# A change to a kernel

A Trainium2 kernel in Tile for eight cores. Each change is traced through the code before it is run; then its result is given, and at the end why.

## The inputs

From the reference program:

~~~python
kernel_name = 'mk_conv_attn_hybrid_d2_conv_nhwc128_r2_4745e6'
~~~

The reference program's inputs, by name, type and shape, before any split over the cores:

~~~text
x: bfloat16 [8, 32, 32, 64]
L0_conv_kernel: bfloat16 [3, 3, 64, 64]
L0_conv_bias: bfloat16 [64]
L0_conv_offset_w: bfloat16 [3, 3, 64, 18]
L0_conv_offset_b: bfloat16 [18]
L1_attn_Wq: bfloat16 [64, 64]
L1_attn_bq: bfloat16 [64]
L1_attn_Wk: bfloat16 [64, 64]
L1_attn_bk: bfloat16 [64]
L1_attn_Wv: bfloat16 [64, 64]
L1_attn_bv: bfloat16 [64]
L1_ffn_gate_w: bfloat16 [32, 64]
L1_ffn_gate_b: bfloat16 [32]
L1_ffn_weight1: bfloat16 [32, 65, 256]
L1_ffn_weight2: bfloat16 [32, 257, 64]
~~~

## The kernel

This version passes the check below.

~~~python
import contextlib
import numpy as np
import ml_dtypes
from concourse import bass, mybir
from concourse.libnrt import PhysicalAddress
from concourse.replica_groups import get_dma_mask_from_physical, logical_to_physical_core_id
ACT = mybir.ActivationFunctionType
ALU = mybir.AluOpType
AX = mybir.AxisListType
BF = mybir.dt.bfloat16
F32 = mybir.dt.float32
I32 = mybir.dt.int32
NA, NX = 6, 19
NPIX = NA * NX
NR = NA + NX
G1 = 18 + 4 * NR
G0 = 5 * NR
GW = 248
NT = 8
def input_shard_spec():
    return {"x": (("core_a", "core_b", "hbm"), None, None, None)}
def _tap_row(k):
    return 18 + NR * (k - 5) if k >= 5 else NR * k
def _consts():
    bf = ml_dtypes.bfloat16
    p = np.arange(128)
    maskq = np.where(p[None, :] > p[:, None], -1e12, 0.0)
    same = (p[None, :] % 32 == p[:, None] % 32).astype(np.float32)
    masks = np.concatenate([maskq, maskq.T, same], axis=1).astype(np.float32).astype(bf)
    sel = np.zeros((128, 9, 128), np.float32)
    coord = np.zeros((128, GW + 1024), np.float32)
    for o in range(18):
        coord[32 + o, o] = 1.0
    for k in range(9):
        r0 = _tap_row(k)
        kx = k % 3
        col0 = r0 if k >= 5 else G1 + r0
        for a in range(NA):
            sel[r0 + a, k, a * NX:(a + 1) * NX] = 1.0
            coord[0, col0 + a] = 2 - a
            coord[1, col0 + a] = 1.0
            coord[32 + 2 * k, col0 + a] = 1.0
        for xi in range(NX):
            sel[r0 + NA + xi, k, xi:NPIX:NX] = 1.0
            coord[0, col0 + NA + xi] = kx - 1 - xi
            coord[2, col0 + NA + xi] = 1.0
            coord[32 + 2 * k + 1, col0 + NA + xi] = 1.0
    pos = np.arange(1024)
    h, w = pos // 32, pos % 32
    coord[0, GW:] = 1.0
    coord[1, GW:] = h % 2
    coord[2, GW:] = np.where(w < 16, w, w - 13)
    coord[32:50, GW:] = 1.0
    return masks, sel.reshape(128, -1).astype(bf), coord.astype(bf)
REACH = 2.0
def _general_consts():
    p = np.arange(128)
    pos = np.arange(1024)
    hw = np.stack([pos // 32, pos % 32]).astype(np.float32)
    pick = np.zeros((64, 18, 128), np.float32)
    for r in range(18):
        pick[r, r] = 1.0
        pick[32 + r % 2, r] = 1.0
    base = np.zeros((128, 9, 9), np.float32)
    for k in range(9):
        for t in range(8):
            base[:, k, t] = k // 3 - 1 - (4 * t + p // 32)
        base[:, k, 8] = k % 3 - 1 - p % 32
    return hw, pick.reshape(64, -1), base.reshape(128, -1)
def _general_deform(tc, nc, t1, x_tok, gp, rep, crd, ones, cbias, kernel):
    PE, DVE, SC, GP, SY = nc.tensor, nc.vector, nc.scalar, nc.gpsimd, nc.sync
    d_hw, d_pick, d_base = (nc.inline_tensor(c, name=n) for c, n in zip(_general_consts(), ("c_hw", "c_pick", "c_base")))
    kf = kernel.rearrange("y x c f -> (y x) c f")
    with tc.tile_pool(name="gsb", bufs=1) as gb, tc.tile_pool(name="gwk", bufs=2) as gw, tc.psum_pool(name="gps", bufs=1) as gs:
        offs = gb.tile([64, 1024], F32, name="g_offs")
        DVE.memset(offs[:], 0.0)
        SY.dma_start(out=offs[32:34, :], in_=d_hw[:, :])
        zero = gb.tile([128, 512], BF, name="g_zero")
        DVE.memset(zero[:], 0.0)
        gn = gb.tile([64, 32, 32], BF, name="g_gn")
        DVE.tensor_copy(gn[:], gp[0:64, 3:35, 1:33])
        gnf = gn[:].rearrange("c h w -> c (h w)")
        for hf in range(2):
            D = gs.tile([128, 512], F32, name="g_D", tag="d0", bufs=2)
            r0 = 3 + 16 * hf
            PE.matmul(D[:], lhsT=crd[:, 0:128], rhs=crd[:, GW + 512 * hf:GW + 512 * hf + 512], start=True, stop=False)
            for ch in range(6):
                ky, xo = ch % 3, (0 if ch < 3 else 2)
                PE.matmul(D[:], lhsT=rep[:, ch, 0:128], rhs=gp[:, r0 + ky - 1:r0 + ky + 15, xo:xo + 32], start=False, stop=(ch == 5))
            DVE.tensor_copy(offs[0:18, hf * 512:(hf + 1) * 512], D[0:18, :])
        acc = gs.tile([128, NT, 64], F32, name="g_acc", tag="a", bufs=1)
        PE.matmul(acc[:], lhsT=ones[:, 0:128], rhs=cbias[:].unsqueeze(1).to_broadcast([128, NT, 64]), start=True, stop=True)
        DVE.tensor_add(t1[:], acc[:], x_tok[:, :, 0, :])
        with tc.For_i(0, 9, 1) as k:
            pick = gb.tile([64, 2, 128], F32, name="g_pick")
            SY.dma_start(out=pick[:].rearrange("r a n -> r (a n)"), in_=d_pick[:, bass.ds(k * 256, 256)])
            base = gb.tile([128, 9], F32, name="g_base")
            SY.dma_start(out=base[:], in_=d_base[:, bass.ds(k * 9, 9)])
            wk = gb.tile([64, 64], BF, name="g_wk")
            SY.dma_start(out=wk[:].unsqueeze(1), in_=kf[bass.ds(k, 1)].rearrange("k c f -> c k f"))
            def hat(D, bias, name):
                h = gw.tile([128, 512], F32, name=name)
                SC.activation(h[:], D[:], ACT.Abs, bias=bias)
                DVE.tensor_scalar(h[:], h[:], 1.0, 1.0, op0=ALU.min, op1=ALU.subtract)
                return h
            yp = gs.tile([128, NT, 64], F32, name="g_yp", tag="y", bufs=1)
            for t in range(NT):
                PE.matmul(yp[:, t, :], lhsT=gnf[:, t * 128:(t + 1) * 128], rhs=wk[:], start=True, stop=True)
            Y = gb.tile([128, NT, 64], BF, name="g_Y")
            DVE.tensor_copy(Y[:], yp[:])
            ac = gs.tile([128, NT, 64], F32, name="g_ac", tag="a", bufs=1)
            PE.matmul(ac[:], lhsT=zero[:, 0:128], rhs=zero[:], start=True, stop=False)
            for hf in range(2):
                Dd = []
                for a in range(2):
                    D = gs.tile([128, 512], F32, name=f"g_D{a}", tag=f"d{a}", bufs=2)
                    PE.matmul(D[:], lhsT=pick[:, a, :], rhs=offs[:, hf * 512:(hf + 1) * 512], start=True, stop=True)
                    Dd.append(D)
                hx = hat(Dd[1], base[:, 8:9], "g_hx")
                for t in range(NT):
                    hy = hat(Dd[0], base[:, t:t + 1], "g_hy")
                    Sg = gw.tile([128, 512], BF, name="g_S")
                    DVE.tensor_mul(Sg[:], hy[:], hx[:])
                    for j in range(4):
                        PE.matmul(ac[:, 4 * hf + j, :], lhsT=Sg[:, j * 128:(j + 1) * 128], rhs=Y[:, t, :], start=False,
                                  stop=(hf == 1 and t == NT - 1 and j == 3))
            DVE.tensor_add(t1[:], t1[:], ac[:])
def kernel(tc, ins, outs):
    nc = tc.nc
    PE, DVE, SC, GP, SY = nc.tensor, nc.vector, nc.scalar, nc.gpsimd, nc.sync
    masks, sel, coord = _consts()
    d_mask = nc.inline_tensor(masks, name="c_mask")
    d_sel = nc.inline_tensor(sel, name="c_sel")
    d_coord = nc.inline_tensor(coord, name="c_coord")
    out = outs[0][:]
    ins = {k: v[:] for k, v in ins.items()}
    with tc.tile_pool(name="sb", bufs=1) as sb, tc.tile_pool(name="wk", bufs=3) as wk:
        SC.preload_act_table_set("natural_log_exp_and_others")
        x_tok = sb.tile([128, NT, 2, 64], BF, name="x_tok")
        xs = ins["x"].rearrange("b h w c -> (b h w) c").rearrange("(j p) c -> p j c", p=128)
        SY.dma_start(out=x_tok[:, 0:4, 0, :], in_=xs[:, 0:4])
        SC.dma_start(out=x_tok[:, 4:8, 0, :], in_=xs[:, 4:8])
        ow = sb.tile([128, 6, 18], BF, name="ow")
        off_w = ins["L0_conv_offset_w"]
        SY.dma_start(out=ow[0:64, 0:3, :], in_=off_w[:, 0].rearrange("y c o -> c y o"))
        SY.dma_start(out=ow[64:128, 0:3, :], in_=off_w[:, 1].rearrange("y c o -> c y o"))
        SY.dma_start(out=ow[0:64, 3:6, :], in_=off_w[:, 2].rearrange("y c o -> c y o"))
        ident = sb.tile([128, 128], BF, name="ident")
        GP.memset(ident[:], 1.0)
        GP.affine_select(ident[:], ident[:], pattern=[[-1, 128]], compare_op=ALU.is_equal, fill=0.0, base=0, channel_multiplier=1)
        ident = ident[:]
        obr = sb.tile([64, 1], BF, name="obr")
        GP.dma_start(out=obr[32:50, :], in_=ins["L0_conv_offset_b"].unsqueeze(1))
        crd = sb.tile([128, GW + 1024], BF, name="crd")
        GP.dma_start(out=crd[:], in_=d_coord[:, :])
        prt = sb.tile([64, 2, 32, 2], F32, name="prt")
        GP.memset(prt[:], 1.0 / 2048)
        GP.affine_select(prt[:], prt[:], pattern=[[0, 2], [-2, 32], [0, 2]], compare_op=ALU.is_ge, fill=0.0, base=0, channel_multiplier=1)
        GP.affine_select(prt[:], prt[:], pattern=[[0, 2], [2, 32], [0, 2]], compare_op=ALU.is_ge, fill=0.0, base=1, channel_multiplier=-1)
        selt = sb.tile([128, 9, 128], BF, name="selt")
        SY.dma_start(out=selt[:], in_=d_sel[:, :].rearrange("p (k n) -> p k n", k=9))
        ones = sb.tile([128, 512], BF, name="ones")
        DVE.memset(ones[:], 1.0)
        nones = sb.tile([128, 128], BF, name="nones")
        DVE.memset(nones[:], -1.0)
        eps = sb.tile([128, 1], F32, name="eps")
        DVE.memset(eps[:], 1e-5)
        rep = sb.tile([128, 6, GW], BF, name="rep")
        DVE.memset(rep[64:128, 3:6, :], 0.0)
        DVE.memset(rep[:, :, G1 + G0:], 0.0)
        gp = sb.tile([128, 38, 34], BF, name="gp")
        DVE.memset(gp[:], 0.0)
        w2 = sb.tile([128, 2, 3, 64], BF, name="w2")
        DVE.memset(w2[:], 0.0)
        cbias = sb.tile([128, 64], BF, name="cbias")
        DVE.memset(cbias[:], 0.0)
        wqkv = sb.tile([128, 3, 64], BF, name="wqkv")
        DVE.memset(wqkv[64:128], 0.0)
        gwT = sb.tile([128, 32], BF, name="gwT")
        DVE.memset(gwT[64:128], 0.0)
        ker = ins["L0_conv_kernel"]
        w01 = sb.tile([128, 3, 64], BF, name="w01")
        for hf in range(2):
            SY.dma_start(out=w01[64 * hf:64 * hf + 64], in_=ker[hf].rearrange("x c f -> c x f"))
            SY.dma_start(out=w2[64 * hf:64 * hf + 64, hf], in_=ker[2].rearrange("x c f -> c x f"))
        SY.dma_start(out=cbias[0:1, :], in_=ins["L0_conv_bias"].unsqueeze(0))
        cb = sb.tile([128, 384], BF, name="cb")
        SY.dma_start(out=cb[:], in_=d_mask[:, :])
        maskq, maskk, same = cb[:, 0:128], cb[:, 128:256], cb[:, 256:384]
        for n, (a, b) in enumerate((("L1_attn_Wq", "L1_attn_bq"), ("L1_attn_Wk", "L1_attn_bk"), ("L1_attn_Wv", "L1_attn_bv"))):
            SY.dma_start(out=wqkv[0:64, n, :], in_=ins[a])
            SY.dma_start(out=wqkv[64:65, n, :], in_=ins[b].unsqueeze(0))
        gw = sb.tile([32, 64], BF, name="gw")
        for t in range(2):
            SY.dma_start(out=gw[16 * t:16 * t + 16], in_=ins["L1_ffn_gate_w"][t::2])
        gbr = sb.tile([128, 32], BF, name="gbr")
        SY.dma_start(out=gbr[64:65, :], in_=ins["L1_ffn_gate_b"].unsqueeze(0))
        w1t = sb.tile([128, 16, 256], BF, name="w1t")
        for t in range(2):
            SY.dma_start(out=w1t[64 * t:64 * t + 64], in_=ins["L1_ffn_weight1"][t::2, 0:64].rearrange("e d h -> d e h"))
        b1 = sb.tile([32, 256], BF, name="b1")
        for t in range(2):
            SY.dma_start(out=b1[16 * t:16 * t + 16], in_=ins["L1_ffn_weight1"][t::2, 64, :])
        w2t = sb.tile([128, 2, 32, 64], BF, name="w2t")
        for ch in range(2):
            SY.dma_start(out=w2t[:, ch], in_=ins["L1_ffn_weight2"][:, ch * 128:(ch + 1) * 128, :].rearrange("e p o -> p e o"))
        b2 = sb.tile([32, 64], BF, name="b2")
        for t in range(2):
            SY.dma_start(out=b2[16 * t:16 * t + 16], in_=ins["L1_ffn_weight2"][t::2, 256, :])
        def replicate(eng, dst, src):
            P = src.shape[0]
            eng.tensor_copy(dst[:, :, 0:18], src)
            for c0, k0, nk in ((18, 5, 4), (G1, 0, 5)):
                v = dst[:, :, c0:c0 + nk * NR].rearrange("p n (k r) -> p n k r", k=nk)
                s = src[:, :, 2 * k0:2 * (k0 + nk)].rearrange("p n (k t) -> p n k t", t=2)
                eng.tensor_copy(v[:, :, :, 0:NA], s[:, :, :, 0:1].to_broadcast([P, 3, nk, NA]))
                eng.tensor_copy(v[:, :, :, NA:NR], s[:, :, :, 1:2].to_broadcast([P, 3, nk, NX]))
        replicate(GP, rep[:, 0:3], ow[:, 0:3])
        replicate(DVE, rep[0:64, 3:6], ow[0:64, 3:6])
        obf = sb.tile([64, 1], F32, name="obf")
        GP.tensor_copy(obf[32:50], obr[32:50])
        crm = GP.tensor_scalar(crd[32:50, 0:GW], crd[32:50, 0:GW], obf[32:50], None, op0=ALU.mult)
        ev = [sb.tile([128, 7, 256], BF, name=f"ev{h}") for h in range(2)]
        nT = sb.tile([128, 1024], BF, name="nT")
        n2T = sb.tile([128, 1024], BF, name="n2T")
        with tc.issue_after(crm.ins):
            for z in (nT, n2T):
                GP.memset(z[64:128, :], 0.0)
                GP.memset(z[64:65, :], 1.0)
        S = sb.tile([NPIX, 9, 1024], BF, name="S")
        win = sb.tile([128, 66, 64], BF, name="win")
        lnh = [sb.tile([128, 1024], BF, name=f"lnh{g}") for g in range(2)]
        gh = sb.tile([128, 39 * NX], BF, name="gh")
        GP.memset(gh[:, 38 * NX:], 0.0)
        t1 = sb.tile([128, NT, 64], F32, name="t1")
        far = sb.tile([18, 1024], BF, name="far")
        farb = sb.tile([128, 1], BF, name="farb")
        fari = sb.tile([1, 1], I32, name="fari")
        vaug = sb.tile([128, NT, 65], BF, name="vaug")
        t2 = sb.tile([128, NT, 64], BF, name="t2")
        t2T = sb.tile([64, 1024], BF, name="t2T")
        n1 = sb.tile([128, NT, 64], BF, name="n1")
        n2 = sb.tile([128, NT, 64], BF, name="n2")
        uT = sb.tile([128, 1024], BF, name="uT")
        Msb = sb.tile([128, 128], BF, name="Msb")
        wT = sb.tile([64, 2, 65], BF, name="wT")
        cand = sb.tile([32, 4, 8], F32, name="cand")
        samef = sb.tile([128, 128], F32, name="samef")
        onesf = sb.tile([128, 64], F32, name="onesf")
        pld = sb.tile([128, 32], BF, name="pld")
        eye2 = sb.tile([128, 64], BF, name="eye2")
        ot4 = sb.tile([128, 4, 32], BF, name="ot4")
        own = sb.tile([128, 2, 16], F32, name="own")
        Abig = sb.tile([128, 4, 256], BF, name="Abig")
        with tc.issue_after(crm.ins):
            GP.memset(vaug[:, :, 64:65], 1.0)
            GP.memset(Msb[:], 0.0)
            GP.tensor_copy(gwT[64:65, :].rearrange("p (t m) -> p t m", t=2), gbr[64:65, :].rearrange("p (m t) -> p t m", t=2))
            GP.tensor_copy(samef[:], same)
            GP.memset(onesf[:], 1.0)
            GP.memset(pld[:], 0.0)
            GP.tensor_copy(eye2[0:64], ident[0:64, 0:64])
            GP.tensor_copy(eye2[64:128], ident[64:128, 64:128])
            GP.memset(own[:], 0.0)
            for t in range(2):
                GP.memset(own[64 * t:64 * t + 64, t], 1.0)
            GP.memset(Abig[:], 0.0)
            for e in ev:
                GP.memset(e[:], 0.0)
        def rstd(dst, var):
            SC.activation(dst, var, ACT.Ln, bias=eps[:])
            SC.activation(dst, dst, ACT.Exp, scale=-0.5)
        dms = sb.tile([128, NT, 128], BF, name="dms")
        def moments(hf):
            a = 4 * hf
            mvt = wk.tile([128, 4, 2], F32, name="lnmv")
            rs = wk.tile([128, 4], F32, name="lnrs")
            sts = [wk.tile([128, 6], F32, name="lnst", bufs=4) for i in range(4)]
            for i in range(5):
                if i < 4:
                    DVE.bn_stats(sts[i][:], t1[:, a + i])
                if i:
                    DVE.bn_aggr(mvt[:, i - 1], sts[i - 1][:])
            rstd(rs[:], mvt[:, :, 1])
            return mvt, rs
        def normed(hf, mvt, rs):
            a = 4 * hf
            if hf:
                nb = wk.tile([128, 4], F32, name="lnnb")
                DVE.scalar_tensor_tensor(nb[:], mvt[:, :, 0], -1.0, rs[:], op0=ALU.mult, op1=ALU.mult)
            for i in range(4):
                if i == 1 and hf:
                    SC.activation(n1[:, a + i], t1[:, a + i], ACT.Identity, bias=nb[:, i:i + 1], scale=rs[:, i:i + 1])
                else:
                    (GP if i % 2 else DVE).tensor_scalar(n1[:, a + i], t1[:, a + i], mvt[:, i, 0:1], rs[:, i:i + 1], op0=ALU.subtract, op1=ALU.mult)
        def flip(hf, bank):
            a = 4 * hf
            tp = bank([64, 512], BF, "tp")
            for i in range(4):
                PE.transpose(tp[:, i * 128:(i + 1) * 128], n1[:, a + i], ident)
            (DVE.tensor_copy if hf else SC.copy)(nT[0:64, hf * 512:(hf + 1) * 512], tp[:])
        def queries(hf, bank):
            cs = slice(hf * 512, (hf + 1) * 512)
            up = bank([128, 512], F32, "up")
            PE.matmul(up[:], lhsT=Msb[:], rhs=nT[:, cs], start=True, stop=True)
            SC.copy(uT[:, cs], up[:])
        def values(hf, bank):
            a, b = 4 * hf, 4 * hf + 4
            vp = bank([128, 4, 64], F32, "vp")
            for i in range(4):
                PE.matmul(vp[:, i, :], lhsT=nT[:, (a + i) * 128:(a + i + 1) * 128], rhs=wqkv[:, 2, :], start=True, stop=True)
            SC.copy(vaug[:, a:b, 0:64], vp[:])
        def peak(q, bank):
            nk = q + 1
            mx = wk.tile([128, 2], F32, name="mx", bufs=5)
            for n, c in enumerate(range(0, nk, 4)):
                ce = min(c + 4, nk)
                sc = bank([128, 512], F32, "sc")
                PE.matmul(sc[:, 0:(ce - c) * 128], lhsT=uT[:, q * 128:(q + 1) * 128], rhs=nT[:, c * 128:ce * 128], start=True, stop=(q >= ce))
                if q < ce:
                    PE.matmul(sc[:, (q - c) * 128:(ce - c) * 128], lhsT=ident, rhs=maskq, start=False, stop=True)
                DVE.tensor_reduce(mx[:, n:n + 1], sc[:, 0:(ce - c) * 128], axis=AX.X, op=ALU.max)
            if nk > 4:
                DVE.tensor_max(mx[:, 0:1], mx[:, 0:1], mx[:, 1:2])
            return mx
        def diag(q, mx):
            SC.activation(dms[:, q], ident, ACT.Copy, scale=mx[:, 0:1])
        def early(bank):
            normed(0, *moments(0))
            flip(0, bank)
            queries(0, bank)
            values(0, bank)
        with tc.psum_pool(name="psA", bufs=1) as ps:
            def bank(shape, dt, name, tag="v", bufs=2):
                return ps.tile(shape, dt, name=name, tag=tag, bufs=bufs)
            def warm(n, src):
                wm = bank([128, 512], F32, "wm", "c", 1)
                for _ in range(n):
                    PE.matmul(wm[:], lhsT=ones[:, 0:128], rhs=src, start=True, stop=True)
            warm(6, ones[:])
            xsq = sb.tile([128, NT, 64], BF, name="xsq")
            for hf in range(2):
                a, b = 4 * hf, 4 * hf + 4
                SC.activation(xsq[:, a:b], x_tok[:, a:b, 0, :], ACT.Square)
                DVE.tensor_copy(x_tok[:, a:b, 1, :], x_tok[:, a:b, 0, :])
            xTa = bank([128, 12, 32], BF, "xTa", "x", 1)
            xTb = bank([128, 20, 32], BF, "xTb", "d", 2)
            sums = bank([64, 2], F32, "sums")
            for j in range(NT):
                PE.matmul(sums[:, 0:1], lhsT=x_tok[:, j, 0, :], rhs=ones[:, 0:1], start=(j == 0), stop=(j == NT - 1))
            for j in range(NT):
                sqm = PE.matmul(sums[:, 1:2], lhsT=xsq[:, j], rhs=ones[:, 0:1], start=(j == 0), stop=(j == NT - 1))
            mv = sb.tile([64, 2], F32, name="mv")
            DVE.tensor_copy(mv[:], sums[:])
            gst = bank([128, 2], F32, "gst")
            gmm = PE.matmul(gst[:], lhsT=prt[:].rearrange("p a b c -> p (a b c)"), rhs=mv[:], start=True, stop=True)
            with tc.issue_after(sqm.ins):
                warm(2, ones[:])
            for j in range(NT):
                PE.transpose(xTa[:, 4 * j:4 * j + 4] if j < 3 else xTb[:, 4 * j - 12:4 * j - 8], x_tok[:, j].rearrange("p a c -> p (a c)"), ident)
            gm = sb.tile([128, 4], F32, name="gm")
            DVE.tensor_copy(gm[:, 0:1], gst[:, 0:1])
            DVE.scalar_tensor_tensor(gm[:, 1:2], gm[:, 0:1], gm[:, 0:1], gst[:, 1:2], op0=ALU.mult, op1=ALU.subtract)
            SC.activation(gm[:, 2:3], gm[:, 1:2], ACT.Ln, bias=eps[:], scale=-1.0)
            SC.activation(gm[:, 2:3], gm[:, 2:3], ACT.Exp, scale=-0.5)
            DVE.scalar_tensor_tensor(gm[:, 3:4], gm[:, 0:1], -1.0, gm[:, 2:3], op0=ALU.mult, op1=ALU.mult)
            with tc.issue_after(gmm.ins):
                warm(7, ones[:])
            for p0, xo in ((0, 1), (64, 0)):
                pr = slice(p0, p0 + 64)
                SC.activation(gp[pr, 3:15, xo:xo + 32], xTa[pr], ACT.Identity, bias=gm[pr, 3:4], scale=gm[pr, 2:3])
                DVE.tensor_scalar(gp[pr, 15:35, xo:xo + 32], xTb[pr], gm[pr, 0:1], gm[pr, 2:3], op0=ALU.subtract, op1=ALU.mult)
            def offsets(hf):
                cs = slice(hf * 512, (hf + 1) * 512)
                for g, c0 in enumerate((G1, 0)):
                    D = bank([128, 512], F32, "D", "d", 2)
                    r0 = 3 + 16 * hf
                    PE.matmul(D[:], lhsT=crd[:, c0:c0 + 128], rhs=crd[:, GW + 512 * hf:GW + 512 * hf + 512], start=True, stop=False)
                    for ch in range(6):
                        ky = ch % 3
                        xo = 0 if ch < 3 else 2
                        PE.matmul(D[:], lhsT=rep[:, ch, c0:c0 + 128],
                                  rhs=gp[:, r0 + ky - 1:r0 + ky + 15, xo:xo + 32], start=False, stop=(ch == 5))
                    mn = wk.tile([128, 512], F32, name="mn")
                    dc = wk.tile([128, 512], F32, name="dc")
                    DVE.tensor_scalar(dc[:].bitcast(I32), D[:].bitcast(I32), 0x7FFFFFFF, None, op0=ALU.bitwise_and)
                    DVE.tensor_scalar(mn[:], dc[:], 1.0 - 2.0 ** -24, None, op0=ALU.min)
                    SC.activation(lnh[g][:, cs], mn[:], ACT.Ln, bias=1.0, scale=-1.0)
                    if g == 1:
                        GP.tensor_scalar(far[:, cs], dc[0:18, :], REACH, None, op0=ALU.is_gt)
            def windows(q0, q1):
                for q in range(q0, q1):
                    n = min(8, 33 - q * 8)
                    wp = bank([128, 8, 128], BF, "wp", "x", 1)
                    for i in range(n):
                        r = q * 8 + i
                        PE.transpose(wp[:, i, :], gh[:, r * NX:r * NX + 128], ident)
                    DVE.tensor_copy(win[:, q * 16:q * 16 + 2 * n, :].rearrange("p a b -> p (a b)"), wp[:, 0:n, :].rearrange("p a b -> p (a b)"))
            val01 = sb.tile([128, NT, 3, 128], BF, name="val01")
            val2 = sb.tile([128, 4, 3, 128], BF, name="val2")
            Sv = S[:].rearrange("q k (h w) -> q k h w", h=32)
            def sampling(hf):
                cs = slice(hf * 512, (hf + 1) * 512)
                for k in range(9):
                    L = bank([128, 512], F32, "L", "l", 2)
                    PE.matmul(L[:], lhsT=selt[:, k, :], rhs=lnh[k // 5][:, cs], start=True, stop=True)
                    SC.activation(S[:, k, cs], L[0:NPIX, :], ACT.Exp)
            def gather_conv(hf):
                cps = bank([128, 4, 64], F32, "cps", "c", 1)
                PE.matmul(cps[:], lhsT=ones[:, 0:128], rhs=cbias[:].unsqueeze(1).to_broadcast([128, 4, 64]), start=True, stop=False)
                def sample(dst, po, t, ky):
                    dv = dst[po:po + 64].rearrange("c x (b w) -> c x b w", b=4)
                    for ii in range(2):
                        i = 2 * t + ii
                        for j in range(2):
                            PE.matmul(dv[:, :, 2 * ii:2 * ii + 2, 16 * j:16 * j + 16], lhsT=win[0:NPIX, (2 * i + ky) * 2 + j, :],
                                      rhs=Sv[:, 3 * ky:3 * ky + 3, 2 * i:2 * i + 2, 16 * j:16 * j + 16], start=True, stop=True)
                for t in range(4 * hf, 4 * hf + 4):
                    v01 = bank([128, 3, 128], F32, "v01")
                    for ky in range(2):
                        sample(v01, 64 * ky, t, ky)
                    (SC.copy if hf and t % 2 else DVE.tensor_copy)(val01[:, t], v01[:])
                    for kx in range(3):
                        PE.matmul(cps[:, t - 4 * hf, :], lhsT=val01[:, t, kx, :], rhs=w01[:, kx, :], start=False, stop=False)
                for s in (2 * hf, 2 * hf + 1):
                    v2 = bank([128, 3, 128], F32, "v2", "d", 2)
                    for t in (2 * s, 2 * s + 1):
                        sample(v2, 64 * (t % 2), t, 2)
                    (SC.copy if hf else DVE.tensor_copy)(val2[:, s], v2[:])
                    for t in (2 * s, 2 * s + 1):
                        for kx in range(3):
                            PE.matmul(cps[:, t - 4 * hf, :], lhsT=val2[:, s, kx, :], rhs=w2[:, t % 2, kx, :], start=False, stop=(kx == 2 and t % 4 == 3))
                a, b = 4 * hf, 4 * hf + 4
                DVE.tensor_add(t1[:, a:b], cps[:], x_tok[:, a:b, 0, :])
            gh3 = gh[:, 0:38 * NX].rearrange("p (h w) -> p h w", w=NX)
            offsets(0)
            DVE.tensor_copy(gh3[0:64], gp[0:64, :, 1:1 + NX])
            DVE.tensor_copy(gh3[64:128], gp[64:128, :, 13:13 + NX])
            windows(0, 5)
            sampling(0)
            offsets(1)
            gather_conv(0)
            xbank = lambda shape, dt, name: bank(shape, dt, name, "x", 1)
            for n in range(2):
                wtp = xbank([64, 65], BF, "wtp")
                PE.transpose(wtp[:], wqkv[0:65, n, :], ident[0:65, 0:65])
                DVE.tensor_copy(wT[:, n, :], wtp[:])
            gtp = xbank([64, 32], BF, "gtp")
            PE.transpose(gtp[:], gw[:], ident[0:32, 0:32])
            DVE.tensor_copy(gwT[0:64, :], gtp[:])
            mps = xbank([65, 65], F32, "mps")
            PE.matmul(mps[:], lhsT=wT[:, 0, :], rhs=wT[:, 1, :], start=True, stop=True)
            DVE.tensor_scalar_mul(Msb[0:65, 0:65], mps[:], 0.125)
            sampling(1)
            nfar = bank([128, 2], F32, "nfar", "c", 1)
            for j in range(NT):
                PE.matmul(nfar[:, 0:1], lhsT=far[:, j * 128:(j + 1) * 128], rhs=ones[0:18, 0:1], start=(j == 0), stop=(j == NT - 1))
            DVE.tensor_copy(farb[:], nfar[:, 0:1])
            PE.matmul(nfar[0:1, 1:2], lhsT=farb[:], rhs=ones[:, 0:1], start=True, stop=True)
            DVE.tensor_scalar_min(fari[:], nfar[0:1, 1:2], 1.0)
            flag = nc.values_load(fari[:], min_val=0, max_val=1)
            with tc.high_priority():
                early(xbank)
            gather_conv(1)
        with tc.If(flag > 0):
            _general_deform(tc, nc, t1, x_tok, gp, rep, crd, ones, cbias, ker)
            with tc.psum_pool(name="gps2", bufs=1) as ps2:
                early(lambda shape, dt, name: ps2.tile(shape, dt, name=name, tag="g", bufs=2))
        with tc.psum_pool(name="psB", bufs=1) as ps:
            def mbank(shape, dt, name):
                return ps.tile(shape, dt, name=name, tag="m", bufs=2)
            def sbank(shape, dt, name):
                return ps.tile(shape, dt, name=name, tag="s", bufs=3)
            pTs = {}
            tf = sb.tile([128, NT, 64], F32, name="tf")
            mv2 = sb.tile([128, NT, 2], F32, name="mv2")
            rs2 = sb.tile([128, NT], F32, name="rs2")
            def weigh(q):
                nk = q + 1
                pTs[q] = pT = wk.tile([128, NT, 128], BF, name="pT", bufs=8)
                for c in range(0, nk, 4):
                    ce = min(c + 4, nk)
                    st = ps.tile([128, 4, 128], F32, name="st", tag="t", bufs=2)
                    PE.matmul(st[:, 0:ce - c, :], lhsT=nones[:], rhs=dms[:, q].unsqueeze(1).to_broadcast([128, ce - c, 128]), start=True, stop=False)
                    for kt in range(c, ce):
                        PE.matmul(st[:, kt - c, :], lhsT=nT[:, kt * 128:(kt + 1) * 128], rhs=uT[:, q * 128:(q + 1) * 128], start=False, stop=(kt != q and kt == ce - 1))
                        if kt == q:
                            PE.matmul(st[:, kt - c, :], lhsT=ident, rhs=maskk, start=False, stop=True)
                    SC.activation(pT[:, c:ce, :], st[:, 0:ce - c, :], ACT.Exp)
            os = {}
            def attend(a):
                os[a] = o = mbank([128, 2, 65], F32, "o")
                for q in (a + 1, a):
                    for kt in range(q + 1):
                        PE.matmul(o[:, q - a, :], lhsT=pTs[q][:, kt, :], rhs=vaug[:, kt, :], start=(kt == 0), stop=(kt == q))
            def settle(a):
                o = os[a]
                rc = wk.tile([128, 2], F32, name="rc")
                sts = [wk.tile([128, 6], F32, name="lnst2", bufs=4) for _ in range(2)]
                DVE.reciprocal(rc[:], o[:, :, 64])
                for i in (1, 0):
                    DVE.scalar_tensor_tensor(tf[:, a + i], o[:, i, 0:64], rc[:, i:i + 1], t1[:, a + i], op0=ALU.mult, op1=ALU.add)
                for i in (1, 0):
                    DVE.bn_stats(sts[i][:], tf[:, a + i])
                for i in (1, 0):
                    DVE.bn_aggr(mv2[:, a + i], sts[i][:])
            def spin(n, w=512, tag="g", bufs=1):
                wm = ps.tile([128, 512], F32, name="wm", tag=tag, bufs=bufs)
                for _ in range(n):
                    PE.matmul(wm[:, 0:w], lhsT=ones[:, 0:128], rhs=ones[:, 0:w], start=True, stop=True)
            def scale(a, eng):
                for q in (a, a + 1):
                    eng.tensor_scalar(n2[:, q], tf[:, q], mv2[:, q, 0:1], rs2[:, q:q + 1], op0=ALU.subtract, op1=ALU.mult)
            def spread(a, n=2):
                rstd(rs2[:, a:a + n], mv2[:, a:a + n, 1])
            def turn(a):
                c = a // 2
                tp = sbank([64, 256], BF, "tp2")
                for i in range(2):
                    PE.transpose(tp[:, i * 128:(i + 1) * 128], n2[:, a + i], ident)
                SC.copy(n2T[0:64, c * 256:(c + 1) * 256], tp[:])
            def route(a):
                c = a // 2
                PE.matmul(LG[32 * c:32 * c + 32, :], lhsT=gwT[:], rhs=n2T[:, c * 256:(c + 1) * 256], start=True, stop=True)
            def best(c):
                DVE.max(cand[:, c], LG[32 * c:32 * c + 32, :])
            with tc.manual_schedule(engines={mybir.EngineType.PE, mybir.EngineType.DVE, mybir.EngineType.Activation, mybir.EngineType.Pool}):
                mvt, rs = moments(1)
                mx = {}
                spin(2)
                mx[1] = peak(1, sbank)
                normed(1, mvt, rs)
                mx[3] = peak(3, sbank)
                spin(3)
                flip(1, mbank)
                diag(1, mx[1])
                mx[2] = peak(2, sbank)
                diag(3, mx[3])
                for c0 in (768, 512):
                    up = mbank([128, 256], F32, "up")
                    PE.matmul(up[:], lhsT=Msb[:], rhs=nT[:, c0:c0 + 256], start=True, stop=True)
                    SC.copy(uT[:, c0:c0 + 256], up[:])
                weigh(3)
                mx[0] = peak(0, sbank)
                diag(2, mx[2])
                mx[7] = peak(7, sbank)
                diag(0, mx[0])
                weigh(1)
                weigh(2)
                mx[6] = peak(6, sbank)
                diag(7, mx[7])
                values(1, mbank)
                weigh(0)
                mx[5] = peak(5, sbank)
                diag(6, mx[6])
                weigh(7)
                mx[4] = peak(4, sbank)
                diag(5, mx[5])
                attend(2)
                attend(0)
                weigh(6)
                diag(4, mx[4])
                weigh(5)
                settle(2)
                attend(6)
                settle(0)
                spread(0, 4)
                GP.tensor_copy(t2[:, 0:4], tf[:, 0:4])
                weigh(4)
                scale(2, GP)
                settle(6)
                spread(6)
                scale(0, DVE)
                scale(6, GP)
                spin(3)
                attend(4)
                turn(0)
                turn(2)
                t2p = [mbank([64, 512], BF, "t2p")]
                for q in range(4):
                    PE.transpose(t2p[0][:, q * 128:(q + 1) * 128], t2[:, q], ident)
                spin(2)
                SC.copy(t2T[:, 0:512], t2p[0][:])
                LG = ps.tile([128, 256], F32, name="LG", tag="g", bufs=1)
                settle(4)
                GP.tensor_copy(t2[:, 4:8], tf[:, 4:8])
                route(0)
                route(2)
                spread(4)
                best(0)
                best(1)
                scale(4, DVE)
                turn(6)
                route(6)
                spin(1, 512, "t", 2)
                turn(4)
                t2p.append(mbank([64, 512], BF, "t2p"))
                for q in range(4):
                    PE.transpose(t2p[1][:, q * 128:(q + 1) * 128], t2[:, 4 + q], ident)
                best(3)
                route(4)
                best(2)
                fin = sb.tile([128, NT, 64], BF, name="fin")
                lgs = sb.tile([128, 256], F32, name="lgs")
                SC.copy(lgs[:], LG[:])
                SC.copy(t2T[:, 512:1024], t2p[1][:])
                spin(2, 512, "s", 3)
                yps = [ps.tile([128, 4, 64], F32, name=f"yp{h}", tag="t", bufs=2) for h in range(2)]
                t2v = t2T[:].rearrange("c (p j) -> c j p", j=8)
                for j in range(NT):
                    PE.matmul(yps[j // 4][:, j % 4, :], lhsT=t2v[:, j], rhs=ident[0:64, 0:64], start=(j % 4 == 0), stop=False)
                op = ps.tile([128, 64], F32, name="op", tag="s", bufs=3)
                PE.matmul(op[:], lhsT=same[0:32, :], rhs=b2[:], start=True, stop=False)
                hps = mbank([128, 2, 32], F32, "hps")
                for ch in range(2):
                    PE.matmul(hps[:, ch], lhsT=b1[:, ch * 128:(ch + 1) * 128], rhs=ident[0:32, 0:32], start=(ch == 0), stop=False)
                cf = cand[:].rearrange("p c k -> p (c k)")
                m8 = sb.tile([32, 8], F32, name="m8")
                DVE.max(m8[:], cf)
                rc8 = sb.tile([32, 32], F32, name="rc8")
                DVE.match_replace(rc8[:], m8[:], cf, -3e38)
                sel9 = sb.tile([32, 4, 9], F32, name="sel9")
                DVE.tensor_scalar(sel9[:, :, 8], m8[:, 0:1].to_broadcast([32, 4]), -1.0, None, op0=ALU.mult)
                DVE.tensor_scalar(rc8[:], rc8[:], -2e38, 3e38, op0=ALU.is_ge, op1=ALU.mult)
                DVE.tensor_add(sel9[:, :, 0:8], rc8[:].rearrange("p (c k) -> p c k", c=4), cand[:])
                s128 = sb.tile([128, 9], F32, name="s128")
                for c in range(4):
                    (DVE.tensor_copy if c % 2 == 0 else GP.tensor_copy if c == 1 else SC.copy)(s128[32 * c:32 * c + 32], sel9[:, c])
                E = sb.tile([128, 256], F32, name="E")
                Z = sb.tile([128, 1], F32, name="Z")
                SC.activation(E[:], lgs[:], ACT.Exp, bias=s128[:, 8:9], accum_out=Z[:])
                R = sb.tile([128, 256], F32, name="R")
                DVE.match_replace(R[:], s128[:, 0:8], LG[:], -3e38)
                A = sb.tile([128, 256], BF, name="A")
                DVE.scalar_tensor_tensor(A[:], R[:], -2e38, E[:], op0=ALU.is_lt, op1=ALU.mult)
                Zd = sb.tile([128, 32], F32, name="Zd")
                GP.tensor_scalar(Zd[:], samef[:, 0:32], Z[:], None, op0=ALU.mult)
                zr = sbank([64, 32], F32, "zr")
                PE.matmul(zr[:], lhsT=onesf[:], rhs=Zd[:], start=True, stop=True)
                rzr = sb.tile([64, 32], F32, name="rzr")
                DVE.reciprocal(rzr[:], zr[:])
                At = sb.tile([128, 2, 4, 32], BF, name="At")
                for i in range(2):
                    atp = sbank([128, 4, 32], BF, "atp")
                    PE.transpose(atp[:].rearrange("p c e -> p (c e)"), A[:, i * 128:(i + 1) * 128], ident)
                    (SC.copy if i else DVE.tensor_copy)(At[:, i], atp[:])
                for c in range(4):
                    GP.tensor_copy(Abig[32 * c:32 * c + 32, c], A[32 * c:32 * c + 32])
                pp = mbank([64, 32], F32, "pp")
                for n, j in enumerate((0, 2, 4, 6, 1, 3, 5, 7)):
                    PE.matmul(pp[:], lhsT=n2[:, j], rhs=At[:, j % 2, j // 2, :], start=(n == 0), stop=(n == NT - 1))
                for t in range(2):
                    DVE.tensor_mul(pld[64 * t:64 * t + 64, 16 * t:16 * t + 16], pp[:, 16 * t:16 * t + 16], rzr[:, 16 * t:16 * t + 16])
                zps = sbank([128, 1], F32, "zps")
                PE.matmul(zps[:], lhsT=samef[:], rhs=Z[:], start=True, stop=True)
                rZ = sb.tile([128, 1], F32, name="rZ")
                DVE.reciprocal(rZ[:], zps[:])
                for ch in range(2):
                    for m in range(16):
                        PE.matmul(hps[:, ch, m::16], lhsT=w1t[:, m, ch * 128:(ch + 1) * 128], rhs=pld[:, m::16], start=False, stop=(ch == 1 and m == 15))
                hm = sb.tile([128, 2, 32], BF, name="hm")
                SC.activation(hm[:], hps[:], ACT.Gelu)
                opt = sbank([128, 16, 2], F32, "opt")
                for m in range(16):
                    for ch in range(2):
                        PE.matmul(opt[:, m, :], lhsT=w2t[:, ch, 2 * m:2 * m + 2, :].rearrange("p e f -> p (e f)"), rhs=hm[:, ch, m::16], start=(ch == 0), stop=(ch == 1))
                DVE.tensor_mul(ot4[:].rearrange("p c (t m) -> p c t m", t=2), opt[:].rearrange("p m t -> p t m").unsqueeze(1).to_broadcast([128, 4, 2, 16]),
                               own[:].unsqueeze(1).to_broadcast([128, 4, 2, 16]))
                PE.matmul(op[:], lhsT=ot4[:].rearrange("p c e -> p (c e)"), rhs=eye2[:], start=False, stop=True)
                oe = sb.tile([128, 64], BF, name="oe")
                DVE.tensor_scalar_mul(oe[:], op[:], rZ[:])
                for j in range(NT):
                    PE.matmul(yps[j // 4][:, j % 4, :], lhsT=Abig[:].rearrange("e c (p j) -> e j (c p)", j=8)[:, j], rhs=oe[:], start=False, stop=(j % 4 == 3))
                DVE.tensor_copy(fin[:, 0:4], yps[0][:])
                SC.copy(fin[:, 4:8], yps[1][:])
        of = out.rearrange("b h w c -> b (h w c)").rearrange("b (p f) -> p b f", p=128)
        SY.dma_start(out=of[:, 0, :], in_=fin[:].rearrange("p j c -> p (j c)"))
        with tc.collective(replica_groups=[list(range(8))], shared_outs=[e[:] for e in ev], sems=4) as cc:
            for arm in tc.SwitchCoreId([mybir.EngineType.Pool]):
                first = arm.logical - arm.logical % 8
                cores = [logical_to_physical_core_id(first + r, arm.node_id_4) for r in range(8)]
                me = arm.logical % 8
                root = PhysicalAddress.from_phys(cores[0], node_id=arm.node_id_4)
                mask = [get_dma_mask_from_physical(c, cores[0]) for c in cores]
                if not me:
                    cc.wait_entry_barrier(synchronizes=[e[:] for e in ev])
                for h in range(2):
                    if me:
                        cc.remote_dma(ev[h][:, me - 1, :], fin[:, 4 * h:4 * h + 4].rearrange("p j c -> p (j c)"), remote_sem=cc.sems[2 * h + (me > 3)],
                                      pid=root.pnc, routing_id=root.rid, dma_engine_mask=mask[me])
                    else:
                        for g, (a, b) in enumerate(((1, 4), (4, 8))):
                            cc.wait_inc(cc.sems[2 * h + g], sum(bin(m).count("1") for m in mask[a:b]), acquire=[ev[h][:, a - 1:b - 1]])
            for h in range(2):
                for g, (a, b) in enumerate(((1, 4), (4, 8))):
                    (SY, SC)[g].dma_start(out=of[:, a:b, h * 256:(h + 1) * 256], in_=ev[h][:, a - 1:b - 1])
~~~

## The check

Each version is built for the chip and then run in the instruction-level simulator with its race detector on. The run must end, and the outputs must be finite and agree with the reference within bounds. A version can fail by a data race, a semaphore race, a deadlock, NaN or inf, wrong values, a read of memory that it has not written, or a refusal by the build. The simulator fills memory that was never written with NaN and refuses most reads of bytes that still belong to an earlier tile. Tile gives a tile its slot at its first write; tiles of one tag take their slots in the order in which the code first writes them, while other ready work may be reordered; a deadlock over slots is found when the kernel is built.

## Change 1, to the kernel above

~~~diff
--- before.py
+++ after.py
@@ -584,26 +584,24 @@
                 LG = ps.tile([128, 256], F32, name="LG", tag="g", bufs=1)
                 settle(4)
                 GP.tensor_copy(t2[:, 4:8], tf[:, 4:8])
+                spread(4)
                 route(0)
                 route(2)
-                spread(4)
-                best(0)
-                best(1)
                 scale(4, DVE)
                 turn(6)
                 route(6)
-                spin(1, 512, "t", 2)
                 turn(4)
                 t2p.append(mbank([64, 512], BF, "t2p"))
                 for q in range(4):
                     PE.transpose(t2p[1][:, q * 128:(q + 1) * 128], t2[:, 4 + q], ident)
-                best(3)
                 route(4)
-                best(2)
                 fin = sb.tile([128, NT, 64], BF, name="fin")
+                top = sb.tile([128, 8], F32, name="top")
+                DVE.max(top[:], LG[:])
+                for c, eng in enumerate((DVE, SC, DVE, DVE)):
+                    (SC.copy if eng is SC else eng.tensor_copy)(cand[:, c], top[32 * c:32 * c + 32])
                 lgs = sb.tile([128, 256], F32, name="lgs")
                 SC.copy(lgs[:], LG[:])
-                SC.copy(t2T[:, 512:1024], t2p[1][:])
                 spin(2, 512, "s", 3)
                 yps = [ps.tile([128, 4, 64], F32, name=f"yp{h}", tag="t", bufs=2) for h in range(2)]
                 t2v = t2T[:].rearrange("c (p j) -> c j p", j=8)
@@ -617,20 +615,23 @@
                 cf = cand[:].rearrange("p c k -> p (c k)")
                 m8 = sb.tile([32, 8], F32, name="m8")
                 DVE.max(m8[:], cf)
+                nmx = sb.tile([128, 1], F32, name="nmx")
+                for c in range(4):
+                    if c % 2:
+                        GP.tensor_scalar(nmx[32 * c:32 * c + 32], m8[:, 0:1], -1.0, None, op0=ALU.mult)
+                    else:
+                        SC.mul(nmx[32 * c:32 * c + 32], m8[:, 0:1], -1.0)
                 rc8 = sb.tile([32, 32], F32, name="rc8")
                 DVE.match_replace(rc8[:], m8[:], cf, -3e38)
-                sel9 = sb.tile([32, 4, 9], F32, name="sel9")
-                DVE.tensor_scalar(sel9[:, :, 8], m8[:, 0:1].to_broadcast([32, 4]), -1.0, None, op0=ALU.mult)
-                DVE.tensor_scalar(rc8[:], rc8[:], -2e38, 3e38, op0=ALU.is_ge, op1=ALU.mult)
-                DVE.tensor_add(sel9[:, :, 0:8], rc8[:].rearrange("p (c k) -> p c k", c=4), cand[:])
-                s128 = sb.tile([128, 9], F32, name="s128")
+                s128 = sb.tile([128, 8], F32, name="s128")
                 for c in range(4):
-                    (DVE.tensor_copy if c % 2 == 0 else GP.tensor_copy if c == 1 else SC.copy)(s128[32 * c:32 * c + 32], sel9[:, c])
+                    DVE.scalar_tensor_tensor(s128[32 * c:32 * c + 32], rc8[:, 8 * c:8 * c + 8], 2e38, cand[:, c], op0=ALU.add, op1=ALU.max)
                 E = sb.tile([128, 256], F32, name="E")
                 Z = sb.tile([128, 1], F32, name="Z")
-                SC.activation(E[:], lgs[:], ACT.Exp, bias=s128[:, 8:9], accum_out=Z[:])
+                SC.activation(E[:], lgs[:], ACT.Exp, bias=nmx[:], accum_out=Z[:])
+                SC.copy(t2T[:, 512:1024], t2p[1][:])
                 R = sb.tile([128, 256], F32, name="R")
-                DVE.match_replace(R[:], s128[:, 0:8], LG[:], -3e38)
+                DVE.match_replace(R[:], s128[:], lgs[:], -3e38)
                 A = sb.tile([128, 256], BF, name="A")
                 DVE.scalar_tensor_tensor(A[:], R[:], -2e38, E[:], op0=ALU.is_lt, op1=ALU.mult)
                 Zd = sb.tile([128, 32], F32, name="Zd")
~~~

### Trace

1. Diff in order.
 - Hunk 1a: `spread(4)` moves ahead of `route(0)`/`route(2)` (ACT, `rs2[:, 4:6]`).
 - Hunk 1b: the four `best` calls go; they read LG (PSUM, tag "g") and wrote `cand[:, c]`.
 - Hunk 1c: `spin(1, 512, "t", 2)` goes (one tile of tag "t").
 - Hunk 1d: new `top` [128, 8]; `DVE.max(top[:], LG[:])`; four copies `cand[:, c]` from `top[32 * c:32 * c + 32]`, c=1 on ACT.
 - Hunk 1e: `SC.copy(t2T[:, 512:1024], t2p[1][:])` leaves the place before the yps tiles.
 - Hunk 2a: new `nmx` [128, 1] from `m8[:, 0:1]`, by ACT (c=0, 2) and Pool (c=1, 3).
 - Hunk 2b: `sel9` goes; `s128` shrinks to [128, 8], made by `scalar_tensor_tensor`.
 - Hunk 2c: the Exp takes `bias=nmx[:]`; the t2T copy reappears after it.
 - Hunk 2d: `match_replace` for R reads `lgs` in place of LG.

2. `spread(4)`: does it read statistics not yet made? It reads `mv2[:, 4:6, 1]`, written by `DVE.bn_aggr(mv2[:, a + i], ...)` in `settle(4)`, two lines above. ACT then writes `rs2[:, 4:6]`, which `scale(4, DVE)` reads afterwards. The routes use `n2T` columns 0:512 and touch neither buffer. The writer stays ahead of the reader.

3. `top` and `cand`: is every logit row present at the max? LG rows 32c come from `route(2c)`: route(0) gives rows 0:32, route(2) 32:64, route(6) 96:128, route(4) 64:96. The last, `route(4)`, is traced before `DVE.max`. So all 128 rows by 256 columns are written. `top` rows 0:32 go to `cand[:, 0]`, 32:64 to `cand[:, 1]`, 64:96 to `cand[:, 2]`, 96:128 to `cand[:, 3]`, each [32, 8]. These are the values `best(c)` gave. Each copy has one input, so the Vector rule on two SBUF inputs in different quadrants does not arise. All 32 by 4 by 8 elements of `cand` are written before `cf` is read.

4. Numerical form of `s128`: does the new formula still mark only the global eight? Formerly a replaced entry gave 0 + cand, and a kept one about 3e38. Now a replaced entry has `rc8 = -3e38`; plus 2e38 is -1e38, and max with cand gives cand. A kept entry of ordinary size plus 2e38 rounds to 2e38, and the max is 2e38, which matches no logit. No sum overflows fp32, whose limit is about 3.4e38. The inputs `rc8[:, 8c:8c+8]` and `cand[:, c]` both start at partition 0, so they share a quadrant; outputs start at 0, 32, 64, 96. R's source `lgs` is the fp32 copy of LG, written by `SC.copy(lgs[:], LG[:])` earlier; a copy of fp32 keeps the values matched against `top`. The result agrees with the earlier selection.

5. `nmx`: four writes cover rows 0:32 (ACT), 32:64 (Pool), 64:96 (ACT), 96:128 (Pool), all before the Exp reads it. Pool touches only `m8` and `nmx`, both SBUF, so the Trainium skill's ban on Pool reaching PSUM (page "PSUM — Partial Sum Buffer") is not met. The bias is -max, as `s128[:, 8:9]` was.

6. Slots and cycles. Tag "m", two slots: o of `attend(4)`, then t2p[0], t2p[1], hps, pp. t2p[1] now lives until the moved copy. hps can use the slot that `SC.copy(t2T[:, 0:512], t2p[0][:])` frees. pp needs a further slot, freed by the moved copy on ACT; that copy stands after the Exp, whose inputs are `lgs` and `nmx`, neither depending on pp. PE reaches pp only after the A transposes, which already need E. No cycle appears. Tag "t": two yps tiles follow the weigh tiles, whose Exp reads are earlier; the removed spin only frees demand. Tag "g": LG's last reader is now `SC.copy(lgs...)`, with no successor waiting.

7. The moved t2T copy: who reads columns 512:1024, and when? After the yps tiles are named, the unchanged lines run:
 `t2v = t2T[:].rearrange("c (p j) -> c j p", j=8)`
 `PE.matmul(yps[j // 4][:, j % 4, :], lhsT=t2v[:, j], ...)` for j in 0..7.
 Column index is 8p + j, with p from 0 to 127. For j=0, p=0 reads column 0, p=63 reads 504, p=64 reads 512, p=127 reads 1016. For j=4, p=64 reads 516. For j=7, p=127 reads 1023. Every one of the eight matmuls takes half its stationary columns from 512:1024.

8. Is there another writer of those columns ahead of the loop? t2T is made by `sb.tile([64, 1024], BF, name="t2T")` with no memset. The first writer is `SC.copy(t2T[:, 0:512], t2p[0][:])`, covering 0:512 only. The second is the moved line, now after `SC.activation(E[:], ...)`, which is after `m8`, which is after the op, hps and yps matmuls. Nothing else names t2T.

9. Could scheduling repair the order? Dependencies come from the traced order of accesses, so the eight reads stand before the write: the copy becomes a write after a read and must wait for the matmuls. PE and ACT are also listed in `tc.manual_schedule`. The reordering therefore holds on every schedule: the first j=0 matmul reads 64 by 64 elements nobody has written. The copy later fills t2T, with no reader left.

10. Consequence on the data, were the read let through: the NaN filler, or bytes of an earlier tile, enters `yps[0]` partitions 64:128, then `fin`. The later matmul with `start=False` only adds to it. The origin is the read itself, ahead of any NaN reaching an output.

11. Weighing: selection, bias, slots and engine rules hold. The moved copy leaves the yps matmuls reading half of t2T before its only writer, certainly and not by timing. The forecast is a failure as a read of never-written memory; NaN in the output would be the same fault seen later.

Verdict before the run: it reads memory that it has not written, or goes out of bounds (chance of passing: 3 in 100).

### Result

The version read memory that it had not written, or went out of bounds.

~~~text
concourse.bass_interp.WorkerFailure: Worker process crashed during simulation: 1 (exit code 1), 2 (exit code 1), 3 (exit code 1), 4 (exit code 1), 5 (exit code 1), 6 (exit code 1), 7 (exit code 1), 8 (exit code 1)
Worker 1 raised RuntimeError: Attempt to read data for sbuf tensor t2T_204 (id: 46) accessed memory that's partially uninitialized
(The other workers' errors are in this exception's `raised`, and on stderr.)
~~~

## Trying a fix

Step 7, with steps 8 and 9, found this fault. The message's partially uninitialized `t2T_204` is `t2T`, whose columns 512:1024 the `yps` matmuls read before the moved `SC.copy`. The repair must put that copy ahead of the loop; its old place after `SC.copy(lgs[:], LG[:])` does so.

~~~diff
--- before.py
+++ after.py
@@ -603,4 +603,5 @@
                 lgs = sb.tile([128, 256], F32, name="lgs")
                 SC.copy(lgs[:], LG[:])
+                SC.copy(t2T[:, 512:1024], t2p[1][:])
                 spin(2, 512, "s", 3)
                 yps = [ps.tile([128, 4, 64], F32, name=f"yp{h}", tag="t", bufs=2) for h in range(2)]
@@ -630,5 +631,4 @@
                 Z = sb.tile([128, 1], F32, name="Z")
                 SC.activation(E[:], lgs[:], ACT.Exp, bias=nmx[:], accum_out=Z[:])
-                SC.copy(t2T[:, 512:1024], t2p[1][:])
                 R = sb.tile([128, 256], F32, name="R")
                 DVE.match_replace(R[:], s128[:], lgs[:], -3e38)
~~~

Both halves of `t2T` are written before `t2v` is read, so every stationary column of the eight matmuls holds data. The copy needs only the four transposes into `t2p[1]`, which precede it, and it frees that slot of tag "m" before `pp`, so no cycle arises. A second fault could hide in the new selection, `nmx` or `top`, since the run stopped earlier; their values and partition ranges recount correctly, so the risk is small. Chance of passing: 92 in 100.

The patched version passed the check.

The run confirms that all of `t2T` is written before the `yps` matmuls, and that the rest of the change passes as one program; no hunk was tested alone, and the patched version was not run on a chip. The patch cures the fault. It gives up the copy's place behind the Exp on ACT. Any line after the four transposes into `t2p[1]` and ahead of the `for j in range(NT)` loop over `yps` would also put the write before the reads.

## Why change 1 failed

The rule is the check's own: no read of memory never written. Tile orders accesses to the same bytes as traced, so it cannot bring a later write of those bytes ahead of a read. Before the change, the copy's place after `SC.copy(lgs[:], LG[:])` protected the loop.

A chip would be harmed too (not run): it would multiply whatever SBUF held in those columns into `yps` and `fin`, and the late copy would have no reader.

The trace in hindsight. The forecast was right. Steps 7 to 9 decided it, and the result confirms the tensor and the kind of failure.

Step 10 is incomplete even for a read let through: "enters `yps[0]` partitions 64:128" names one tile, and j = 4 to 7 would bring other columns of the same unwritten half into partitions 64:128 of `yps[1]`; both tiles would be hit.

Step 6 holds: hps can take the slot that the copy of t2p[0] frees, since o of `attend(4)`, t2p[0], t2p[1], hps share two slots. Its absence of a cycle is supported by the message, which comes from simulation after a completed build. The patched version passed with the new selection and `nmx` in place, which agrees with steps 3 to 5.

To carry over. When a copy that fills part of a tile is moved later, list every reader of that tile, rearranged views included, and check that the copy still precedes the first that touches the bytes it fills; a strided view can touch the late half on its very first read.
